# First layer norm split: batches 4 to 7 moved into attention iterations 0 and 1, with new staging buffers and a reordered prologue

A Trainium2 kernel in raw Bass, reviewed for correctness before it was run.

## The reference

~~~python
import numpy as np
import jax
import jax.numpy as jnp
def _softmax(x, axis=-1):
    return jax.nn.softmax(x, axis=axis)
def _gelu(x):
    return jax.nn.gelu(x, approximate=True)
def _silu(x):
    return jax.nn.silu(x)
def _sigmoid(x):
    return jax.nn.sigmoid(x)
def _layernorm(x, axis=-1, eps=1e-05):
    m = jnp.mean(x, axis=axis, keepdims=True)
    v = jnp.var(x, axis=axis, keepdims=True)
    return (x - m) / jnp.sqrt(v + eps)
def _scatter_add(tgt, idx, src, axis=0):
    return tgt.at[idx].add(src)
def _segment_sum(src, seg, n):
    return jax.ops.segment_sum(src, seg, n)
kernel_name = 'mk_adaln_d1_jaxref_r8_d9799a'
def setup_inputs(seed: int=0):
    np.random.seed(seed)
    _w = jnp.asarray
    def _L0_attn_setup():
        import math
        import jax, jax.numpy as jnp
        import numpy as np
        N_HEADS = 16
        D_KV = 64
        NUM_BUCKETS = 32
        MAX_DISTANCE = 128
        def _relative_position_bucket(relative_position, num_buckets=NUM_BUCKETS, max_distance=MAX_DISTANCE):
            num_buckets //= 2
            n = -relative_position
            ret = (n < 0).astype(jnp.int32) * num_buckets
            n = jnp.abs(n)
            max_exact = num_buckets // 2
            is_small = n < max_exact
            val_if_large = max_exact + (jnp.log(jnp.maximum(n, 1).astype(jnp.float32) / max_exact) / math.log(max_distance / max_exact) * (num_buckets - max_exact)).astype(jnp.int32)
            val_if_large = jnp.minimum(val_if_large, num_buckets - 1)
            return ret + jnp.where(is_small, n, val_if_large)
        key = jax.random.key(seed)
        ks = jax.random.split(key, 6)
        B, S, D = (2, 256, 128)
        scale = 0.02
        return {'x': jax.random.normal(ks[0], (B, S, D), dtype=jnp.float32), 'Wq': jax.random.normal(ks[1], (D, N_HEADS * D_KV), dtype=jnp.float32) * scale, 'Wk': jax.random.normal(ks[2], (D, N_HEADS * D_KV), dtype=jnp.float32) * scale, 'Wv': jax.random.normal(ks[3], (D, N_HEADS * D_KV), dtype=jnp.float32) * scale, 'Wo': jax.random.normal(ks[4], (N_HEADS * D_KV, D), dtype=jnp.float32) * scale, 'rel_emb': jax.random.normal(ks[5], (NUM_BUCKETS, N_HEADS), dtype=jnp.float32) * scale}
    _L0_attn_in = _L0_attn_setup()
    def _L0_ffn_setup():
        import jax, jax.numpy as jnp
        import numpy as np
        D_MODEL = 128
        HIDDEN = 512
        N_ROUTING = 2
        key = jax.random.key(seed)
        ks = jax.random.split(key, 10)
        s = 0.02
        x = jax.random.normal(ks[0], (4, 512, D_MODEL), dtype=jnp.float32)
        gate_w = jax.random.normal(ks[1], (N_ROUTING, D_MODEL), dtype=jnp.float32) * s
        w1 = jax.random.normal(ks[2], (N_ROUTING, D_MODEL, HIDDEN), dtype=jnp.float32) * s
        b1 = jax.random.normal(ks[3], (N_ROUTING, HIDDEN), dtype=jnp.float32) * s
        w2 = jax.random.normal(ks[4], (N_ROUTING, HIDDEN, D_MODEL), dtype=jnp.float32) * s
        b2 = jax.random.normal(ks[5], (N_ROUTING, D_MODEL), dtype=jnp.float32) * s
        sw1 = jax.random.normal(ks[6], (D_MODEL, HIDDEN), dtype=jnp.float32) * s
        sb1 = jax.random.normal(ks[7], (HIDDEN,), dtype=jnp.float32) * s
        sw2 = jax.random.normal(ks[8], (HIDDEN, D_MODEL), dtype=jnp.float32) * s
        sb2 = jax.random.normal(ks[9], (D_MODEL,), dtype=jnp.float32) * s
        return {'x': x, 'gate_w': gate_w, 'w1': w1, 'b1': b1, 'w2': w2, 'b2': b2, 'sw1': sw1, 'sb1': sb1, 'sw2': sw2, 'sb2': sb2}
    _L0_ffn_in = _L0_ffn_setup()
    _L0_c = _w((lambda *s: np.random.randn(*s).astype(np.float32) * 0.05)(8, 128))
    _L0_wmod = _w((lambda *s: np.random.randn(*s).astype(np.float32) * 0.05)(128, 6 * 128) * 128 ** (-0.5))
    _d = {'L0_attn_x': _L0_attn_in['x'], 'L0_attn_Wq': _L0_attn_in['Wq'], 'L0_attn_Wk': _L0_attn_in['Wk'], 'L0_attn_Wv': _L0_attn_in['Wv'], 'L0_attn_Wo': _L0_attn_in['Wo'], 'L0_attn_rel_emb': _L0_attn_in['rel_emb'], 'L0_ffn_gate_w': _L0_ffn_in['gate_w'], 'L0_ffn_w1': _L0_ffn_in['w1'], 'L0_ffn_b1': _L0_ffn_in['b1'], 'L0_ffn_w2': _L0_ffn_in['w2'], 'L0_ffn_b2': _L0_ffn_in['b2'], 'L0_ffn_sw1': _L0_ffn_in['sw1'], 'L0_ffn_sb1': _L0_ffn_in['sb1'], 'L0_ffn_sw2': _L0_ffn_in['sw2'], 'L0_ffn_sb2': _L0_ffn_in['sb2'], 'L0_c': _L0_c, 'L0_wmod': _L0_wmod}
    _x0 = _d['L0_attn_x']
    _d['L0_attn_x'] = jax.random.normal(jax.random.fold_in(jax.random.key(seed), 1), (8, 512, 128), dtype=_x0.dtype)
    del _x0
    return _d
def reference(L0_attn_x, L0_attn_Wq, L0_attn_Wk, L0_attn_Wv, L0_attn_Wo, L0_attn_rel_emb, L0_ffn_gate_w, L0_ffn_w1, L0_ffn_b1, L0_ffn_w2, L0_ffn_b2, L0_ffn_sw1, L0_ffn_sb1, L0_ffn_sw2, L0_ffn_sb2, L0_c, L0_wmod):
    def _L0_attn_ref(x, Wq, Wk, Wv, Wo, rel_emb):
        import math
        import jax, jax.numpy as jnp
        import numpy as np
        N_HEADS = 16
        D_KV = 64
        NUM_BUCKETS = 32
        MAX_DISTANCE = 128
        def _relative_position_bucket(relative_position, num_buckets=NUM_BUCKETS, max_distance=MAX_DISTANCE):
            num_buckets //= 2
            n = -relative_position
            ret = (n < 0).astype(jnp.int32) * num_buckets
            n = jnp.abs(n)
            max_exact = num_buckets // 2
            is_small = n < max_exact
            val_if_large = max_exact + (jnp.log(jnp.maximum(n, 1).astype(jnp.float32) / max_exact) / math.log(max_distance / max_exact) * (num_buckets - max_exact)).astype(jnp.int32)
            val_if_large = jnp.minimum(val_if_large, num_buckets - 1)
            return ret + jnp.where(is_small, n, val_if_large)
        B, S, D = x.shape
        H, Dk = (N_HEADS, D_KV)
        def shape(t):
            return t.reshape(B, S, H, Dk).transpose(0, 2, 1, 3)
        q = shape(x @ Wq)
        k = shape(x @ Wk)
        v = shape(x @ Wv)
        scores = jnp.einsum('bhqd,bhkd->bhqk', q, k)
        ctx_pos = jnp.arange(S)[:, None]
        mem_pos = jnp.arange(S)[None, :]
        rp_bucket = _relative_position_bucket(mem_pos - ctx_pos)
        position_bias = rel_emb[rp_bucket].transpose(2, 0, 1)[None]
        weights = jax.nn.softmax(scores + position_bias, axis=-1)
        context = jnp.einsum('bhqk,bhkd->bhqd', weights, v)
        context = context.transpose(0, 2, 1, 3).reshape(B, S, H * Dk)
        return context @ Wo
    def _L0_ffn_ref(x, gate_w, w1, b1, w2, b2, sw1, sb1, sw2, sb2):
        import jax, jax.numpy as jnp
        import numpy as np
        D_MODEL = 128
        HIDDEN = 512
        N_ROUTING = 2
        B, S, D = x.shape
        xf = x.reshape(-1, D)
        gate_scores = xf @ gate_w.T
        gate_probs = jax.nn.softmax(gate_scores, axis=-1)
        top1 = jnp.argmax(gate_probs, axis=-1)
        one_hot = jax.nn.one_hot(top1, N_ROUTING, dtype=xf.dtype)
        masked = xf[None, :, :] * one_hot.T[:, :, None]
        h = jax.nn.relu(jnp.einsum('end,edh->enh', masked, w1) + b1[:, None, :])
        expert_out = jnp.einsum('enh,ehd->end', h, w2) + b2[:, None, :]
        routing_output = expert_out.sum(axis=0)
        shared = jax.nn.relu(xf @ sw1 + sb1) @ sw2 + sb2
        return (routing_output + shared).reshape(B, S, D)
    x = L0_attn_x
    mod = (_silu(L0_c) @ L0_wmod).reshape(L0_c.shape[0], 6, 1, -1)
    sa, ca, ga, sb, cb, gb = (mod[:, 0], mod[:, 1], mod[:, 2], mod[:, 3], mod[:, 4], mod[:, 5])
    ga = (2 * (ga >= 0) - 1) * jnp.maximum(jnp.abs(ga), 0.25)
    gb = (2 * (gb >= 0) - 1) * jnp.maximum(jnp.abs(gb), 0.25)
    h = _layernorm(x, axis=-1) * (1 + ca) + sa
    x = x + ga * _L0_attn_ref(h, L0_attn_Wq, L0_attn_Wk, L0_attn_Wv, L0_attn_Wo, L0_attn_rel_emb)
    h = _layernorm(x, axis=-1) * (1 + cb) + sb
    x = x + gb * _L0_ffn_ref(h, L0_ffn_gate_w, L0_ffn_w1, L0_ffn_b1, L0_ffn_w2, L0_ffn_b2, L0_ffn_sw1, L0_ffn_sb1, L0_ffn_sw2, L0_ffn_sb2)
    return x
_drawn_inputs = setup_inputs
def setup_inputs(seed=0):
    import zlib
    import numpy as np
    out = dict(_drawn_inputs(seed))
    spreads = {}
    factors = {'L0_attn_Wq': 8.0,
     'L0_attn_Wk': 8.0,
     'L0_attn_Wv': 8.0,
     'L0_attn_Wo': 8.0,
     'L0_attn_rel_emb': 8.0,
     'L0_ffn_gate_w': 4.448,
     'L0_ffn_w1': 3.794,
     'L0_ffn_b1': 22.677,
     'L0_ffn_w2': 3.107,
     'L0_ffn_b2': 7.428,
     'L0_ffn_sw1': 3.837,
     'L0_ffn_sb1': 29.946,
     'L0_ffn_sw2': 3.105,
     'L0_ffn_sb2': 24.48}
    for name, (base, spread) in spreads.items():
        noise = np.random.default_rng([zlib.crc32(name.encode()), seed]).standard_normal(out[name].shape)
        drawn = base * np.exp(spread * noise) if base else spread * noise
        out[name] = jnp.asarray(drawn.astype(out[name].dtype))
    for name, factor in factors.items():
        out[name] = (out[name] * factor).astype(out[name].dtype)
    return out
~~~

## The kernel before

This version passed the check below.

Parts that the change does not touch are left out, as marked.

~~~python
from contextlib import ExitStack
import numpy as np
import concourse.bass as bass
from concourse import mybir
F32 = mybir.dt.float32
F16 = mybir.dt.float16
BF16 = mybir.dt.bfloat16
ALU = mybir.AluOpType
ACT = mybir.ActivationFunctionType
AXX = mybir.AxisListType.X
P = 128
B, S, D = 8, 512, 128
H, DK = 16, 64
TPB = S // P
TILES = B * TPB
PAIRS = H // 2
ITERS = B * PAIRS
RING = 3
UNROLL = 6
LOOPS = (ITERS - 4) // UNROLL
HID, EXPERTS = 512, 3
HC = HID // P
CHUNKS = EXPERTS * HC
EPS = 1e-5
BUCKETS, EXACT = 32, 8
FAR = 91
BAND = 2 * FAR + P - 2
OFFS = 2 * (FAR + P - 2) + 1
M_ROW = DK
M_SCALE = 32.0
FAR_ROW = M_ROW + 1
WQ, WK, WV, WO = 0, 1024, 2048, 3072
W1 = 4096
W2 = W1 + EXPERTS * HID
WCOLS = W2 + EXPERTS * HC * D
POOL_LO = (3,)
DVE_LO = (0, 1, 2)
# ... lines 38 to 65 left out
def adaln_program(nc, ins, consts, out):
    x_d = ins["L0_attn_x"].rearrange("b s d -> (b s) d").rearrange("(t p) d -> p t d", p=P)
    out_d = out.rearrange("b s d -> (b s) d").rearrange("(t p) d -> p t d", p=P)
    bias_scratch = nc.dram_tensor("bias_scratch", (P, H, OFFS), F32, kind="Internal").ap()
    ctx = ExitStack()
    with ctx:
        ctx.enter_context(nc.allow_non_contiguous_dma(reason="small transposed vectors"))
        def sb(name, shape, dt=F32):
            return ctx.enter_context(nc.sbuf_tensor(name, shape, dt))
        def sem(name):
            return ctx.enter_context(nc.semaphore(name))
        bank = [ctx.enter_context(nc.psum_tensor(f"bank{i}", [P, 512], F32)) for i in range(8)]
# ... lines 78 to 91 left out
        VP = DK + 2
# ... lines 93 to 121 left out
        gateT = sb("gateT", [P, 2])
        ones = sb("ones", [P, P])
        gate_hi = sb("gate_hi", [P, 2 * P], F16)
        gate_lo = sb("gate_lo", [P, 2 * P], F16)
        stats = sb("stats", [P, TILES * 6])
        mean_var = sb("mean_var", [P, TILES * 2])
        var_eps = sb("var_eps", [P, TILES])
        minus_half = sb("minus_half", [P, TILES])
        rstd = sb("rstd", [P, TILES])
        xn = [probs[:, 0:2 * S], pair_hi[:, :].bitcast(F32)]
        h32 = [probs[:, 2 * S:4 * S], pair_lo[:, :].bitcast(F32)]
        hid = probs[:, 0:4 * S]
        hid_lo = probs_lo[:, 0:4 * S]
        xm = probs_lo[:, 4 * S:8 * S]
        moe_T = ctx_n
        back_T = ctxT
        def mod_col(i, b):
            return mod[:, bass.ds(i * B + b, 1)]
        (tables_in, buckets_in, x0_in, x_in, c_in, rel_in, ffn_small_in, wq_in, wk_in, wv_in, wo_in, ffn_w_in, wmod_in,
         bias_out, bias_in, far_in, spread_a, spread_b, stored) = map(
# ... lines 142 to 168 left out
        PV, PROJ, TURN, WOUT = bank[4], bank[5], bank[6], bank[7]
# ... lines 170 to 176 left out
                    iteration(UNROLL * j + 2 + u, 2 + u)
            iteration(ITERS - 2, ITERS - 2)
            iteration(ITERS - 1, ITERS - 1)
        def batches(eng, experts):
            experts(0, 0)
            with eng.Fori(0, B // 2 - 1) as j:
                for u in range(2):
                    experts(2 * j + 1 + u, (1 + u) % 2)
            experts(B - 1, 1)
        def is_at(it, n):
            return isinstance(it, int) and it == n
        FIRST = 2 * P
        w_pieces = [(WQ, FIRST), (WK, FIRST), (WV, FIRST), (WQ + FIRST, 1024 - FIRST), (WK + FIRST, 1024 - FIRST),
                    (WV + FIRST, 1024 - FIRST), (WO, 1024), (W1, 1024), (W1 + 1024, 512), (W2, 1024), (W2 + 1024, 512)]
        w_piece_in = [(wq_in, 16), (wk_in, 16), (wv_in, 16), (wq_in, 16), (wk_in, 16), (wv_in, 16), (wo_in, 16)] + [
            (ffn_w_in, 64)] * 4
        ATTN_PIECES = 7
        def w_part(t, o, n):
            if o < WV:
# ... lines 196 to 206 left out
        def _(sp):
            def load(o, src, done):
                sp.dma_start(w_view(o, src), src).then_inc(done, 16)
            sp.dma_start(x[:, 0:S].rearrange("p (t d) -> p t d", d=D), x_d[:, 0:TPB, :]).then_inc(x0_in, 16)
            load(WQ, ins["L0_attn_Wq"], wq_in)
            load(WK, ins["L0_attn_Wk"], wk_in)
            sp.dma_start(wmod[:, :], ins["L0_wmod"]).then_inc(wmod_in, 16)
            load(WV, ins["L0_attn_Wv"], wv_in)
            BH = H // 4
# ... lines 216 to 219 left out
            def biases_in(k, pieces_out):
                sp.wait_ge(bias_out, 16 * pieces_out)
                toeplitz = bass.AP(tensor=bias_scratch.tensor,
                                   offset=bias_scratch.offset + k * BH * OFFS + P - 1,
                                   ap=[[H * OFFS - 1, P], [OFFS, BH], [1, BAND]])
                sp.dma_start(exp_bias[:, k * BH * BAND:(k + 1) * BH * BAND].rearrange("p (h c) -> p h c", h=BH),
                             toeplitz).then_inc(bias_in, 16)
            sp.wait_ge(bias_row, 1)
            biases_out(0)
            sp.dma_start(x[:, S:B * S].rearrange("p (t d) -> p t d", d=D), x_d[:, TPB:TILES, :]).then_inc(x_in, 16)
            biases_in(0, 1)
            load(WO, ins["L0_attn_Wo"].rearrange("(g p) n -> p g n", p=P), wo_in)
            def max_row_in(n, ring, hh):
                sp.wait_ge(mrow_done, 2 * n + hh + 1)
                o = slot(ring, hh)
                sp.dma_start(q_ext[M_ROW:M_ROW + 1, o:o + S].rearrange("o (t c) -> o t c", c=P),
                             max_row[:, hh * P:hh * P + P]).then_inc(mrow_in[hh], 16)
            def spread(dst, src, done):
                sp.dma_start(dst.rearrange("p (h c) -> p h c", h=2), src).then_inc(done, 16)
            def spread_q(n, ring):
                o = slot(ring, 0)
                sp.wait_ge(qkv_hi, 3 * n + 1)
                spread(q_hilo[0:DK, o:o + 2 * S], pair_hi[:, 0:S], spread_a)
                spread(q_ext[0:DK, o:o + 2 * S], pair_hi[:, 0:S], spread_b)
                sp.wait_ge(qkv_lo, 3 * n + 1)
                spread(q_hilo[DK:P, o:o + 2 * S], pair_lo[:, 0:S], spread_a)
            def spread_k(n, ring):
                o = slot(ring, 0)
                sp.wait_ge(qkv_hi, 3 * n + 2)
                spread(k_hihi[0:DK, o:o + 2 * S], pair_hi[:, S:2 * S], spread_a)
                spread(k_hihi[DK:P, o:o + 2 * S], pair_hi[:, S:2 * S], spread_a)
                sp.wait_ge(qkv_lo, 3 * n + 2)
                at = (((n + PAIRS) << 1) & (2 * PAIRS - 2)) << 9
                spread(k_lo[0:DK, bass.ds(at, 2 * S)], pair_lo[:, S:2 * S], spread_b)
            def iteration(it, i):
                max_row_in(it, i % RING, 1)
                if not is_at(it, ITERS - 2) and not is_at(it, ITERS - 1):
                    spread_q(it + 2, (i + 2) % RING)
                    spread_k(it + 2, (i + 2) % RING)
                if not is_at(it, ITERS - 1):
                    max_row_in(it + 1, (i + 1) % RING, 0)
                if is_at(it, 0):
                    for k in range(1, 4):
                        biases_in(k, 4)
                    load(W1, ins["L0_ffn_w1"].rearrange("e d h -> d e h"), ffn_w_in)
                    load(W1 + 1024, ins["L0_ffn_sw1"], ffn_w_in)
                    load(W2, ins["L0_ffn_w2"].rearrange("e (c p) d -> p (e c) d", p=P), ffn_w_in)
                    load(W2 + 1024, ins["L0_ffn_sw2"].rearrange("(c p) d -> p c d", p=P), ffn_w_in)
            sp.wait_ge(far_in, 16)
            spread_q(0, 0)
            spread_k(0, 0)
            max_row_in(0, 0, 0)
            spread_q(1, 1)
            spread_k(1, 1)
# ... lines 274 to 276 left out
            with sp.Fori(0, B) as b:
                sp.wait_ge(y_done, b + 1)
                sp.dma_start(out_d[:, bass.ds(b * TPB, TPB), :],
                             x[:, bass.ds(b * S, S)].rearrange("p (t d) -> p t d", d=D)).then_inc(stored, 16)
            sp.wait_ge(stored, 16 * B)
        @block.gpsimd
        def _(pool):
            pool.dma_start(relT[:, :], ins["L0_attn_rel_emb"].rearrange("n h -> h n")).then_inc(rel_in, 16)
            pool.dma_start(buckets[:, :], consts["buckets"]).then_inc(buckets_in, 16)
            pool.memset(minus_half[:, :], -0.5).then_inc(halves, 1)
            pool.memset(v_hi[:, :], 1.0).then_inc(ones_in_v, 1)
            pool.wait_ge(halves, 1)
            def first_rstd(b):
                o = b * TPB
                pool.wait_ge(ln[0]["eps"], b + 1)
                pool.tensor_tensor(rstd[:, o:o + TPB], var_eps[:, o:o + TPB], minus_half[:, 0:TPB],
                                   ALU.pow).then_inc(ln[0]["rstd"], 1)
            def first_lo(b):
                pool.wait_ge(ln[0]["hi"], b + 1)
                pool.tensor_tensor(hT_lo[:, b * S:b * S + S], h32[0][:, (b % 2) * S:(b % 2) * S + S],
                                   hT_hi[:, b * S:b * S + S], ALU.subtract).then_inc(ln[0]["lo"], 1)
            def second_rstd(b, par):
                s = ln[1]
                o = par * TPB
                pool.wait_ge(s["eps"], b + 1)
                pool.tensor_tensor(rstd[:, o:o + TPB], var_eps[:, o:o + TPB], minus_half[:, 0:TPB],
                                   ALU.pow).then_inc(s["rstd"], 1)
            def second_lo(b):
                s = ln[1]
                pool.wait_ge(s["hi"], b + 1)
                at = bass.ds(b * S, S)
                pool.tensor_tensor(hT_lo[:, at], h32[1][:, :], hT_hi[:, at], ALU.subtract).then_inc(s["lo"], 1)
            for b in range(3):
                first_rstd(b)
                if b == 1:
                    pool.dma_start(b1T[:, 0:2 * HC].rearrange("p (e c) -> p e c", e=2),
                                   ins["L0_ffn_b1"].rearrange("e (c p) -> p e c", p=P)).then_inc(ffn_small_in, 16)
                    pool.dma_start(b1T[:, 2 * HC:3 * HC],
                                   ins["L0_ffn_sb1"].rearrange("(c p) -> p c", p=P)).then_inc(ffn_small_in, 16)
                    pool.dma_start(b2T[:, 0:2], ins["L0_ffn_b2"].rearrange("e p -> p e")).then_inc(ffn_small_in, 16)
                    pool.dma_start(b2T[:, 2:3],
                                   ins["L0_ffn_sb2"].rearrange("(p o) -> p o", o=1)).then_inc(ffn_small_in, 16)
                    pool.dma_start(gateT[:, :], ins["L0_ffn_gate_w"].rearrange("e p -> p e")).then_inc(ffn_small_in, 16)
                    pool.memset(ones[:, :], 1.0).then_inc(ones_filled, 1)
                first_lo(b)
            first_rstd(3)
            for b in range(4, B):
                first_rstd(b)
                first_lo(b - 1)
            first_lo(B - 1)
            pool.wait_ge(w_lo_done, ATTN_PIECES)
            pool.memset(attn_T, 0.0).then_inc(summed, 1)
            pool.wait_ge(bias_in, 16)
            def numerators(n, hh):
                g2 = ((n & (PAIRS - 1)) * 2 + hh) * BAND
                for kt in range(TPB):
                    q0, q1, c0 = band_of(kt)
                    o = (hh * TPB + kt) * S
                    pool.wait_ge(exp_done, 8 * n + 4 * hh + kt + 1)
# ... lines 336 to 347 left out
            def add_pairs(m):
                y = attn_T[:, bass.ds(((m >> 2) & (B - 1)) * S, S)]
                pool.wait_ge(wout_read, m + 2)
                pool.wait_ge(summed, m + 1)
                pool.tensor_tensor(y, y, attn_part[:, :], ALU.add).then_inc(summed, 1)
            def iteration(it, i):
                if not is_at(it, 0) and not is_at(it, 1):
                    context_lo(it - 2)
                numerators(it, 0)
                if is_at(it, ITERS - 1):
                    second_rstd(0, 0)
                numerators(it, 1)
                if is_at(it, ITERS - 1):
                    second_lo(0)
                    context_lo(it - 1)
                if i % 2 == 1 and not is_at(it, 1):
                    add_pairs(it // 2 - 1 if isinstance(it, int) else (it >> 1) - 1)
                if is_at(it, 1):
                    pool.wait_ge(bias_in, 16 * 4)
            attention(pool, iteration)
            context_lo(ITERS - 1)
            add_pairs(ITERS // 2 - 1)
# ... lines 370 to 375 left out
        def _(act):
            act.dma_start(cT[:, 0:B], ins["L0_c"].rearrange("b d -> d b")).then_inc(c_in, 16)
            act.dma_start(tables[:, :], consts["tables"]).then_inc(tables_in, 16)
            act.dma_start(q_ext[DK:P, :].rearrange("p (s c) -> p s c", c=S),
# ... lines 380 to 382 left out
            act.activation(cT[:, B:2 * B], cT[:, 0:B], ACT.Exp, scale=-1.0).then_inc(silu, 1)
            def weights_hi(k):
                o, n = w_pieces[k]
                done, count = w_piece_in[k]
                act.wait_ge(done, count)
                act.activation(w_part(w_hi, o, n), w_source(o, n), ACT.Copy).then_inc(w_hi_done, 1)
            def first_modulate(b):
                s = ln[0]
                o = (b % 2) * S
                act.wait_ge(s["xT"], b + 1)
                if b >= 2:
                    act.wait_ge(s["lo"], b - 1)
                act.activation(h32[0][:, o:o + S], bank[b % 2][:, :], ACT.Identity,
                               bias=mod_col(0, b), scale=mod_col(1, b)).then_inc(s["h32"], 1)
                act.wait_ge(s["h32"], b + 1)
                act.activation(hT_hi[:, b * S:b * S + S], h32[0][:, o:o + S], ACT.Copy).then_inc(s["hi"], 1)
            def far_rows_of(g):
                o = g * 2 * S
                act.activation(k_lo[DK:P, o:o + 4 * S].rearrange("p (a c) -> p a c", c=P),
                               far_tile[DK:P, 2 * g * TPB:(2 * g + 4) * TPB].unsqueeze(2).to_broadcast(
                                   [DK, 4 * TPB, P]), ACT.Copy).then_inc(far_rows, 1)
            def modulate(b):
                s = ln[1]
                act.wait_ge(s["xT"], b + 1)
                if not is_at(b, 0):
                    act.wait_ge(s["lo"], b)
                act.activation(h32[1][:, :], PROJ[:, :], ACT.Identity,
                               bias=mod_col(3, b), scale=mod_col(4, b)).then_inc(s["h32"], 1)
            def modulated_hi(b):
                s = ln[1]
                act.wait_ge(s["h32"], b + 1)
                act.activation(hT_hi[:, bass.ds(b * S, S)], h32[1][:, :], ACT.Copy).then_inc(s["hi"], 1)
            def back_copy(b):
                act.wait_ge(summed, 1 + (b + 1) * (PAIRS // 2))
# ... lines 417 to 430 left out
            def exponentials(n, hh, kts):
                for kt in kts:
# ... lines 433 to 435 left out
                    act.wait_ge(scores_done, 8 * n + 4 * hh + kt + 1)
                    act.activation(probs[:, o:o + S], st_bank(kt)[:, :], ACT.Exp).then_inc(exp_done, 1)
            def pair_hi_part(n, k):
                act.wait_ge(proj_done, 3 * n + k + 1)
                if not (isinstance(n, int) and n == 0):
                    act.wait_ge(spread_a, 64 * n)
                    act.wait_ge(spread_b, 32 * n)
                act.activation(pair_hi[:, k * S:k * S + S], PROJ[:, :], ACT.Copy).then_inc(qkv_hi, 1)
            def v_hi_part(n, ring):
                act.wait_ge(proj_done, 3 * n + 3)
                o = ring * 2 * TPB * VP
# ... lines 447 to 457 left out
            def attn_part_out(m):
                act.wait_ge(wo_done, 2 * m + 2)
                act.wait_ge(summed, m + 1)
                act.activation(attn_part[:, :], WOUT[:, :], ACT.Copy,
                               scale=gates[:, bass.ds((m >> 2) & (B - 1), 1)]).then_inc(wout_read, 1)
            def iteration(it, i):
                project, rate = not is_at(it, ITERS - 2) and not is_at(it, ITERS - 1), not is_at(it, ITERS - 1)
                if not project:
                    for k in (7, 8) if rate else (9, 10):
                        weights_hi(k)
                exponentials(it, 0, (0, 1))
                if project:
                    pair_hi_part(it + 2, 0)
                exponentials(it, 0, (2, 3))
                max_row_out(it, 1)
                if project:
                    pair_hi_part(it + 2, 1)
                exponentials(it, 1, (0, 1))
                exponentials(it, 1, (2, 3))
                if i % 2 == 1 and not is_at(it, 1):
                    attn_part_out(it // 2 - 1 if isinstance(it, int) else (it >> 1) - 1)
                if rate:
                    max_row_out(it + 1, 0)
                else:
                    modulate(0)
                    modulated_hi(0)
                if project:
                    v_hi_part(it + 2, (i + 2) % RING)
                if not is_at(it, 0):
                    context_out(it - 1)
            pair_hi_part(0, 0)
            pair_hi_part(0, 1)
            first_modulate(1)
            weights_hi(3)
            act.wait_ge(ones_in_v, 1)
            v_hi_part(0, 0)
            weights_hi(4)
            weights_hi(5)
            act.wait_ge(far_step, 5)
            far_rows_of(0)
            max_row_out(0, 0)
            first_modulate(2)
            pair_hi_part(1, 0)
            weights_hi(6)
            pair_hi_part(1, 1)
            first_modulate(3)
            v_hi_part(1, 1)
            for b in range(4, B):
                first_modulate(b)
            for g in (2, 4, 6):
                far_rows_of(g)
            act.wait_ge(ln[0]["lo"], B)
            act.wait_ge(gates_ready, 1)
            attention(act, iteration)
            def experts(b, par):
                for c in range(CHUNKS):
                    if c == 1 and is_at(b, 0):
                        context_out(ITERS - 1)
                    if c == 3 and is_at(b, 0):
                        attn_part_out(ITERS // 2 - 1)
                    if c == 3 and not is_at(b, B - 1):
# ... lines 519 to 531 left out
                    act.activation(hid[:, (c % 4) * S:(c % 4) * S + S], bank[c % 2][:, :], ACT.Relu,
                                   bias=b1T[:, e * HC + c % HC:e * HC + c % HC + 1]).then_inc(hid_done, 1)
                act.wait_ge(down_done, CHUNKS * b + CHUNKS)
                if not is_at(b, 0):
                    act.wait_ge(moe_back, b)
                act.activation(moe_T[:, :], bank[2][:, :], ACT.Identity, bias=b2g[:, bass.ds(b, 1)],
                               scale=gates[:, bass.ds(4 * B + b, 1)]).then_inc(moe_done, 1)
            act.wait_ge(ffn_small_in, 16 * 5)
            act.wait_ge(ffn_ready, 1)
            batches(act, experts)
        @block.vector
        def _(dve):
            def first_stats(b):
                s = ln[0]
                for n in range(b * TPB, b * TPB + TPB):
# ... lines 547 to 552 left out
                dve.tensor_scalar(var_eps[:, o:o + TPB], mean_var[:, 2 * o + 1:2 * (o + TPB):2], EPS, None,
                                  ALU.add).then_inc(s["eps"], 1)
            def first_rows(b):
                s = ln[0]
                dve.wait_ge(s["rstd"], b + 1)
                if b >= 2:
                    dve.wait_ge(s["xT"], b - 1)
                for t in range(TPB):
                    n = b * TPB + t
                    o = (b % 2) * S + t * P
                    dve.tensor_scalar(xn[0][:, o:o + P], x[:, n * P:n * P + P], mean_var[:, 2 * n:2 * n + 1],
                                      rstd[:, n:n + 1], ALU.subtract, ALU.mult).then_inc(s["xn"], 1)
            def weights_lo(k):
                o, n = w_pieces[k]
                dve.wait_ge(w_hi_done, k + 1)
# ... lines 568 to 645 left out
            def row_stats(b, par):
                for t in range(TPB):
                    o = (par * TPB + t) * 6
                    dve.bn_stats(stats[:, o:o + 6], x[:, bass.ds(b * S + t * P, P)]).then_inc(ln[1]["stats"], 1)
            def variances(b, par):
                s = ln[1]
# ... lines 652 to 658 left out
            def normalise_rows(b, par):
                dve.wait_ge(ln[1]["rstd"], b + 1)
                for t in range(TPB):
                    n = par * TPB + t
                    dve.tensor_scalar(xn[1][:, t * P:t * P + P], x[:, bass.ds(b * S + t * P, P)],
                                      mean_var[:, 2 * n:2 * n + 1], rstd[:, n:n + 1], ALU.subtract,
                                      ALU.mult).then_inc(ln[1]["xn"], 1)
            def top(n, hh, t):
                if t == 0 and not (isinstance(n, int) and n == 0):
                    dve.wait_ge(topT_done, 2 * n - 1 + hh)
                dve.wait_ge(tops_done, 8 * n + 4 * hh + t + 1)
                dve.reduce_max(row_max[:, hh * TPB + t:hh * TPB + t + 1], s_bank(t)[:, :], AXX).then_inc(top_done, 1)
            def lo(n, hh, kt):
                if kt in POOL_LO:
                    return
                o = (hh * TPB + kt) * S
                dve.wait_ge(band_done, 8 * n + 4 * hh + kt + 1)
                dve.tensor_tensor(probs_lo[:, o:o + S], probs[:, o:o + S],
                                  probs[:, o:o + S].bitcast(BF16)[:, 1:2 * S:2], ALU.subtract).then_inc(lo_dve, 1)
            def pair_lo_part(n, k):
                dve.wait_ge(qkv_hi, 3 * n + k + 1)
                dve.tensor_tensor(pair_lo[:, k * S:k * S + S], PROJ[:, :], pair_hi[:, k * S:k * S + S],
                                  ALU.subtract).then_inc(qkv_lo, 1)
            def v_lo_part(n, ring):
                dve.wait_ge(qkv_hi, 3 * n + 3)
                o, ol = ring * 2 * TPB * VP, ring * 2 * TPB * DK
# ... lines 685 to 698 left out
            def iteration(it, i):
                project, rate = not is_at(it, ITERS - 2) and not is_at(it, ITERS - 1), not is_at(it, ITERS - 1)
                if not project:
                    for k in (7, 8) if rate else (9, 10):
                        weights_lo(k)
                if not project and rate:
                    expert_constants()
                top(it, 1, 0)
                top(it, 1, 1)
                if rate:
                    v_lo_part(it + 1, (i + 1) % RING)
                top(it, 1, 2)
                top(it, 1, 3)
                if not rate:
                    add_attention(0)
                    dve.wait_ge(resid, 1)
                    row_stats(0, 0)
                    dve.wait_ge(ln[1]["stats"], TPB)
                    variances(0, 0)
                if not is_at(it, 0):
# ... lines 719 to 721 left out
                for kt in DVE_LO:
                    lo(it, 0, kt)
                if not rate:
                    normalise_rows(0, 0)
                if rate:
                    top(it + 1, 0, 0)
                    top(it + 1, 0, 1)
                if project:
                    pair_lo_part(it + 2, 1)
                if rate:
                    top(it + 1, 0, 2)
                    top(it + 1, 0, 3)
                if not is_at(it, 0):
                    normalise(it - 1, 1)
                for kt in DVE_LO:
                    lo(it, 1, kt)
            far_constants()
            pair_lo_part(0, 0)
            dve.wait_ge(x_in, 16)
            first_stats(1)
            pair_lo_part(0, 1)
            first_rows(1)
            weights_lo(3)
            v_lo_part(0, 0)
            first_stats(2)
            for t in range(TPB):
                top(0, 0, t)
            first_rows(2)
            pair_lo_part(1, 0)
            weights_lo(4)
            first_stats(3)
            pair_lo_part(1, 1)
            first_rows(3)
            weights_lo(5)
            weights_lo(6)
            first_stats(4)
            for b in range(4, B):
                if b < B - 1:
                    first_stats(b + 1)
                first_rows(b)
            gates_from_mod()
            attention(dve, iteration)
            normalise(ITERS - 1, 0)
            normalise(ITERS - 1, 1)
            def mask(b, e):
                dve.wait_ge(gate_done, b + 1)
                for k, src in enumerate((hT_hi, hT_lo)):
                    o = (2 * e + k) * S
                    dve.scalar_tensor_tensor(xm[:, o:o + S], bank[3][:, :], 0.0, src[:, bass.ds(b * S, S)],
                                             ALU.is_gt if e == 1 else ALU.is_le, ALU.mult).then_inc(masked, 1)
            def block_output(b):
                dve.wait_ge(moe_back, b + 1)
                xb = x[:, bass.ds(b * S, S)]
                dve.tensor_tensor(xb, xb, bank[4][:, :], ALU.add).then_inc(y_done, 1)
            def experts(b, par):
                more = not is_at(b, B - 1)
                for c in range(CHUNKS):
# ... lines 779 to 781 left out
                    if c == 6 and more:
                        dve.wait_ge(ln[1]["stats"], (b + 2) * TPB)
                    dve.wait_ge(hid_done, CHUNKS * b + c + 1)
                    dve.tensor_tensor(hid_lo[:, o:o + S], hid[:, o:o + S],
# ... lines 786 to 802 left out
        def _(pe):
            pe.wait_ge(tables_in, 16)
            pe.wait_ge(rel_step, 2)
            pe.transpose(WOUT[0:BUCKETS, 0:H], relT[:, :], ident[0:H, 0:H]).then_inc(rel_turned, 1)
            pe.wait_ge(buckets_in, 16)
            pe.wait_ge(rel_step, 3)
            pe.matmul(TURN[0:H, 0:OFFS], rel[:, :], onehot, start=True, stop=True).then_inc(rel_mm, 1)
            pe.matmul(WOUT[:, 0:H], select, rel[:, :], start=True, stop=True).then_inc(rel_mm, 1)
            pe.wait_ge(wmod_in, 16)
            pe.wait_ge(silu, 4)
            for i in range(6):
                mm = pe.matmul(PROJ[:, i * B:i * B + B], wmod[:, i * D:i * D + D], cT[:, B:2 * B],
                               start=True, stop=True)
            mm.then_inc(mod_mm, 1)
            def first_turn(b):
                s = ln[0]
                if b >= 2:
                    pe.wait_ge(s["h32"], b - 1)
                pe.wait_ge(s["xn"], TPB * (b + 1))
                for t in range(TPB):
                    o = (b % 2) * S + t * P
                    mm = pe.transpose(bank[b % 2][:, t * P:t * P + P], xn[0][:, o:o + P], ident)
                mm.then_inc(s["xT"], 1)
            def turn_back(b, src):
                for t in range(TPB):
                    mm = pe.transpose(PROJ[:, t * P:t * P + P], src[:, t * P:t * P + P], ident)
                mm.then_inc(attn_back, 1)
            def turn_rows(b):
                pe.wait_ge(resid, b + 1)
                pe.wait_ge(ln[1]["xn"], TPB * b + TPB)
                for t in range(TPB):
                    mm = pe.transpose(PROJ[:, t * P:t * P + P], xn[1][:, t * P:t * P + P], ident)
                mm.then_inc(ln[1]["xT"], 1)
            first_turn(0)
            def q_or_k(n, w, count):
                b, g = (n >> 3) & (B - 1), n & (PAIRS - 1)
                if not (isinstance(n, int) and n == 0 and count == 0):
# ... lines 840 to 845 left out
            def v_proj(n):
# ... lines 847 to 849 left out
                for t in range(TPB):
# ... lines 851 to 854 left out
                    mm = pe.matmul(o, h_lo, wv_hi, start=False, stop=True)
                mm.then_inc(proj_done, 1)
            def rough_scores(n, ring, hh, t):
                idx = 8 * n + 4 * hh + t
                o = slot(ring, hh)
# ... lines 860 to 879 left out
            def turn_tops(n, hh):
# ... lines 881 to 886 left out
                else:
                    pe.wait_ge(mrow_done, 2 * n + 1)
                pe.transpose(TURN[0:TPB, 0:P], row_max[:, hh * TPB:hh * TPB + TPB], ident).then_inc(topT_done, 1)
            def attend(n, ring, hh):
                pe.wait_ge(lo_dve, (2 * n + hh + 1) * len(DVE_LO))
# ... lines 892 to 895 left out
                for t in range(TPB):
                    o = t * (DK + 1)
                    for kt in range(TPB):
# ... lines 899 to 904 left out
                        mm = pe.matmul(PV[:, o:o + DK + 1], probs_lo[:, pcol:pcol + P], vh, start=False,
                                       stop=kt == TPB - 1)
                mm.then_inc(pv_done, 1)
            def turn_context(n):
                pe.wait_ge(norm_done, 2 * n + 2)
# ... lines 910 to 915 left out
                for t in range(TPB):
                    mm = pe.transpose(TURN[:, t * P:t * P + P], ctx_n[:, t * P:t * P + P], ident)
                mm.then_inc(ctxT_done, 1)
            def out_product(n, odd):
                g = n & (PAIRS - 1)
                c_hi = ctxT[:, :].bitcast(BF16)[:, 1:2 * S:2]
                pe.wait_ge(ctx_lo, n + 1)
                if not odd:
                    pe.wait_ge(wout_read, (n >> 1) + 1)
                pe.matmul(WOUT[:, :], w_hi[:, bass.ds(WO + g * P, P)], c_hi, start=not odd, stop=False)
                pe.matmul(WOUT[:, :], w_lo[:, bass.ds(WO + g * P, P)], c_hi, start=False, stop=False)
                pe.matmul(WOUT[:, :], w_hi[:, bass.ds(WO + g * P, P)], ctxT_lo[:, :], start=False,
                          stop=odd).then_inc(wo_done, 1)
            def iteration(it, i):
# ... lines 930 to 935 left out
                rough_scores(it, ring, 1, 3)
                if project:
                    q_or_k(it + 2, WQ, 0)
                if last:
                    pe.wait_ge(summed, 1 + PAIRS // 2)
                    turn_back(0, attn_T[:, 0:S])
                scores(it, ring, 0, 2)
                scores(it, ring, 0, 3)
                turn_tops(it, 1)
                if rate:
                    rough_scores(nxt, nring, 0, 0)
                    rough_scores(nxt, nring, 0, 1)
                if after:
                    attend(it - 1, (i - 1) % RING, 1)
                if project:
                    q_or_k(it + 2, WK, 1)
                if after and not is_at(it, 1):
                    out_product(it - 2, odd=i % 2 == 1)
                scores(it, ring, 1, 0)
# ... lines 955 to 962 left out
                    rough_scores(nxt, nring, 1, 0)
                    rough_scores(nxt, nring, 1, 1)
                if last:
                    turn_rows(0)
                attend(it, ring, 0)
                if project:
                    v_proj(it + 2)
                if after:
                    turn_context(it - 1)
            pe.wait_ge(ln[0]["lo"], 1)
            pe.wait_ge(mod_out, 1)
            pe.wait_ge(w_lo_done, 2)
            q_or_k(0, WQ, 0)
            q_or_k(0, WK, 1)
            first_turn(1)
            pe.wait_ge(w_lo_done, 3)
            v_proj(0)
            for t in range(TPB):
                rough_scores(0, 0, 0, t)
            pe.wait_ge(bias_row, 1)
            turn_tops(0, 0)
            first_turn(2)
            q_or_k(1, WQ, 0)
            q_or_k(1, WK, 1)
            first_turn(3)
            v_proj(1)
            rough_scores(0, 0, 1, 0)
            rough_scores(0, 0, 1, 1)
            for b in range(4, B):
                first_turn(b)
            pe.wait_ge(ln[0]["h32"], B)
            pe.wait_ge(ln[0]["lo"], B)
            pe.wait_ge(w_lo_done, ATTN_PIECES)
            pe.wait_ge(wout_read, 1)
            pe.wait_ge(far_in, 16)
            pe.wait_ge(far_rows, 4)
            attention(pe, iteration)
            def up(b, c):
                e = (2, 0, 1)[c // HC]
                w = W1 + e * HID + (c % HC) * P
                if e == 2:
                    x_hi, x_lo = hT_hi[:, bass.ds(b * S, S)], hT_lo[:, bass.ds(b * S, S)]
                else:
                    x_hi, x_lo = xm[:, 2 * e * S:2 * e * S + S], xm[:, (2 * e + 1) * S:(2 * e + 2) * S]
                    if c % HC == 0:
# ... lines 1008 to 1030 left out
            def gate(b):
                pe.wait_ge(ln[1]["lo"], b + 1)
                if not is_at(b, 0):
                    pe.wait_ge(masked, 4 * b)
                for e in range(2):
# ... lines 1036 to 1039 left out
                    mm = pe.matmul(bank[3][:, :], g_hi, h_lo, start=False, stop=e == 1)
                mm.then_inc(gate_done, 1)
            def turn_moe(b):
                pe.wait_ge(moe_done, b + 1)
# ... lines 1044 to 1047 left out
                for t in range(TPB):
                    mm = pe.transpose(bank[4][:, t * P:t * P + P], moe_T[:, t * P:t * P + P], ident)
                mm.then_inc(moe_back, 1)
            def experts(b, par):
                more = not is_at(b, B - 1)
# ... lines 1053 to 1078 left out
_INS = ['L0_attn_x', 'L0_attn_Wq', 'L0_attn_Wk', 'L0_attn_Wv', 'L0_attn_Wo', 'L0_attn_rel_emb', 'L0_ffn_gate_w',
        'L0_ffn_w1', 'L0_ffn_b1', 'L0_ffn_w2', 'L0_ffn_b2', 'L0_ffn_sw1', 'L0_ffn_sb1', 'L0_ffn_sw2', 'L0_ffn_sb2',
        'L0_c', 'L0_wmod']
def kernel(**inputs):
# ... lines 1083 to 1086 left out
    for name in _INS:
        a = np.ascontiguousarray(inputs[name])
        arrays[f"in_{name}"] = a
        ins[name] = nc.dram_tensor(f"in_{name}", a.shape, mybir.dt.from_np(a.dtype), kind="ExternalInput").ap()
    for name, a in shape_constants().items():
        arrays[f"const_{name}"] = a
        consts[name] = nc.dram_tensor(f"const_{name}", a.shape, mybir.dt.from_np(a.dtype), kind="ExternalInput").ap()
    out = nc.dram_tensor("out_y", (B, S, D), F32, kind="ExternalOutput").ap()
# ... lines 1095 to 1098 left out
~~~

## The change

The change shortens the serial prologue by running the first layer norm only for batches 0 to 3 before attention. Batches 4 to 7 are normalised, transposed, modulated and split inside iterations 0 and 1. Their transposes go through the idle `WOUT` bank. The staging tiles `xn[0]` and `h32[0]` move from `probs` to the not yet loaded FFN part of `w_raw`, and the FFN weight loads are held until the last `lo`. The remaining prologue is re-interleaved so that pair 1's projections overlap pair 0's first scores.

~~~diff
--- before.py
+++ after.py
@@ -127,10 +127,10 @@
         mean_var = sb("mean_var", [P, TILES * 2])
         var_eps = sb("var_eps", [P, TILES])
         minus_half = sb("minus_half", [P, TILES])
         rstd = sb("rstd", [P, TILES])
-        xn = [probs[:, 0:2 * S], pair_hi[:, :].bitcast(F32)]
-        h32 = [probs[:, 2 * S:4 * S], pair_lo[:, :].bitcast(F32)]
+        xn = [w_raw[:, W1:W1 + 2 * S], pair_hi[:, :].bitcast(F32)]
+        h32 = [w_raw[:, W1 + 2 * S:W1 + 4 * S], pair_lo[:, :].bitcast(F32)]
         hid = probs[:, 0:4 * S]
         hid_lo = probs_lo[:, 0:4 * S]
         xm = probs_lo[:, 4 * S:8 * S]
         moe_T = ctx_n
@@ -182,8 +182,11 @@
             with eng.Fori(0, B // 2 - 1) as j:
                 for u in range(2):
                     experts(2 * j + 1 + u, (1 + u) % 2)
             experts(B - 1, 1)
+        FIRST_LN = 4
+        def ln_bank(b):
+            return bank[b % 2] if b < FIRST_LN else WOUT
         def is_at(it, n):
             return isinstance(it, int) and it == n
         FIRST = 2 * P
         w_pieces = [(WQ, FIRST), (WK, FIRST), (WV, FIRST), (WQ + FIRST, 1024 - FIRST), (WK + FIRST, 1024 - FIRST),
@@ -260,8 +263,10 @@
                     max_row_in(it + 1, (i + 1) % RING, 0)
                 if is_at(it, 0):
                     for k in range(1, 4):
                         biases_in(k, 4)
+                if is_at(it, 1):
+                    sp.wait_ge(ln[0]["lo"], B)
                     load(W1, ins["L0_ffn_w1"].rearrange("e d h -> d e h"), ffn_w_in)
                     load(W1 + 1024, ins["L0_ffn_sw1"], ffn_w_in)
                     load(W2, ins["L0_ffn_w2"].rearrange("e (c p) d -> p (e c) d", p=P), ffn_w_in)
                     load(W2 + 1024, ins["L0_ffn_sw2"].rearrange("(c p) d -> p c d", p=P), ffn_w_in)
@@ -305,26 +310,28 @@
                 s = ln[1]
                 pool.wait_ge(s["hi"], b + 1)
                 at = bass.ds(b * S, S)
                 pool.tensor_tensor(hT_lo[:, at], h32[1][:, :], hT_hi[:, at], ALU.subtract).then_inc(s["lo"], 1)
-            for b in range(3):
-                first_rstd(b)
-                if b == 1:
-                    pool.dma_start(b1T[:, 0:2 * HC].rearrange("p (e c) -> p e c", e=2),
-                                   ins["L0_ffn_b1"].rearrange("e (c p) -> p e c", p=P)).then_inc(ffn_small_in, 16)
-                    pool.dma_start(b1T[:, 2 * HC:3 * HC],
-                                   ins["L0_ffn_sb1"].rearrange("(c p) -> p c", p=P)).then_inc(ffn_small_in, 16)
-                    pool.dma_start(b2T[:, 0:2], ins["L0_ffn_b2"].rearrange("e p -> p e")).then_inc(ffn_small_in, 16)
-                    pool.dma_start(b2T[:, 2:3],
-                                   ins["L0_ffn_sb2"].rearrange("(p o) -> p o", o=1)).then_inc(ffn_small_in, 16)
-                    pool.dma_start(gateT[:, :], ins["L0_ffn_gate_w"].rearrange("e p -> p e")).then_inc(ffn_small_in, 16)
-                    pool.memset(ones[:, :], 1.0).then_inc(ones_filled, 1)
-                first_lo(b)
+            first_rstd(0)
+            pool.dma_start(b1T[:, 0:2 * HC].rearrange("p (e c) -> p e c", e=2),
+                           ins["L0_ffn_b1"].rearrange("e (c p) -> p e c", p=P)).then_inc(ffn_small_in, 16)
+            pool.dma_start(b1T[:, 2 * HC:3 * HC],
+                           ins["L0_ffn_sb1"].rearrange("(c p) -> p c", p=P)).then_inc(ffn_small_in, 16)
+            pool.dma_start(b2T[:, 0:2], ins["L0_ffn_b2"].rearrange("e p -> p e")).then_inc(ffn_small_in, 16)
+            pool.dma_start(b2T[:, 2:3], ins["L0_ffn_sb2"].rearrange("(p o) -> p o", o=1)).then_inc(ffn_small_in, 16)
+            pool.dma_start(gateT[:, :], ins["L0_ffn_gate_w"].rearrange("e p -> p e")).then_inc(ffn_small_in, 16)
+            pool.memset(ones[:, :], 1.0).then_inc(ones_filled, 1)
+            first_lo(0)
+            first_rstd(1)
+            first_rstd(2)
+            first_lo(1)
             first_rstd(3)
-            for b in range(4, B):
-                first_rstd(b)
-                first_lo(b - 1)
-            first_lo(B - 1)
+            first_rstd(4)
+            first_lo(2)
+            first_rstd(5)
+            first_rstd(6)
+            first_lo(3)
+            first_rstd(7)
             pool.wait_ge(w_lo_done, ATTN_PIECES)
             pool.memset(attn_T, 0.0).then_inc(summed, 1)
             pool.wait_ge(bias_in, 16)
             def numerators(n, hh):
@@ -355,9 +362,13 @@
                     context_lo(it - 2)
                 numerators(it, 0)
                 if is_at(it, ITERS - 1):
                     second_rstd(0, 0)
+                if is_at(it, 0) or is_at(it, 1):
+                    first_lo(FIRST_LN + 2 * it)
                 numerators(it, 1)
+                if is_at(it, 0) or is_at(it, 1):
+                    first_lo(FIRST_LN + 2 * it + 1)
                 if is_at(it, ITERS - 1):
                     second_lo(0)
                     context_lo(it - 1)
                 if i % 2 == 1 and not is_at(it, 1):
@@ -391,9 +402,9 @@
                 o = (b % 2) * S
                 act.wait_ge(s["xT"], b + 1)
                 if b >= 2:
                     act.wait_ge(s["lo"], b - 1)
-                act.activation(h32[0][:, o:o + S], bank[b % 2][:, :], ACT.Identity,
+                act.activation(h32[0][:, o:o + S], ln_bank(b)[:, :], ACT.Identity,
                                bias=mod_col(0, b), scale=mod_col(1, b)).then_inc(s["h32"], 1)
                 act.wait_ge(s["h32"], b + 1)
                 act.activation(hT_hi[:, b * S:b * S + S], h32[0][:, o:o + S], ACT.Copy).then_inc(s["hi"], 1)
             def far_rows_of(g):
@@ -469,8 +480,10 @@
                 if project:
                     pair_hi_part(it + 2, 0)
                 exponentials(it, 0, (2, 3))
                 max_row_out(it, 1)
+                if is_at(it, 0) or is_at(it, 1):
+                    first_modulate(FIRST_LN + 2 * it)
                 if project:
                     pair_hi_part(it + 2, 1)
                 exponentials(it, 1, (0, 1))
                 exponentials(it, 1, (2, 3))
@@ -484,30 +497,29 @@
                 if project:
                     v_hi_part(it + 2, (i + 2) % RING)
                 if not is_at(it, 0):
                     context_out(it - 1)
+                if is_at(it, 0) or is_at(it, 1):
+                    first_modulate(FIRST_LN + 2 * it + 1)
             pair_hi_part(0, 0)
+            weights_hi(3)
             pair_hi_part(0, 1)
-            first_modulate(1)
-            weights_hi(3)
+            weights_hi(4)
             act.wait_ge(ones_in_v, 1)
             v_hi_part(0, 0)
-            weights_hi(4)
-            weights_hi(5)
+            first_modulate(1)
+            pair_hi_part(1, 0)
             act.wait_ge(far_step, 5)
             far_rows_of(0)
+            weights_hi(5)
+            pair_hi_part(1, 1)
             max_row_out(0, 0)
             first_modulate(2)
-            pair_hi_part(1, 0)
+            v_hi_part(1, 1)
             weights_hi(6)
-            pair_hi_part(1, 1)
             first_modulate(3)
-            v_hi_part(1, 1)
-            for b in range(4, B):
-                first_modulate(b)
             for g in (2, 4, 6):
                 far_rows_of(g)
-            act.wait_ge(ln[0]["lo"], B)
             act.wait_ge(gates_ready, 1)
             attention(act, iteration)
             def experts(b, par):
                 for c in range(CHUNKS):
@@ -704,8 +716,10 @@
                 if not project and rate:
                     expert_constants()
                 top(it, 1, 0)
                 top(it, 1, 1)
+                if is_at(it, 0) or is_at(it, 1):
+                    first_rows(FIRST_LN + 2 * it)
                 if rate:
                     v_lo_part(it + 1, (i + 1) % RING)
                 top(it, 1, 2)
                 top(it, 1, 3)
@@ -727,8 +741,10 @@
                     top(it + 1, 0, 0)
                     top(it + 1, 0, 1)
                 if project:
                     pair_lo_part(it + 2, 1)
+                if is_at(it, 0) or is_at(it, 1):
+                    first_rows(FIRST_LN + 2 * it + 1)
                 if rate:
                     top(it + 1, 0, 2)
                     top(it + 1, 0, 3)
                 if not is_at(it, 0):
@@ -739,27 +755,28 @@
             pair_lo_part(0, 0)
             dve.wait_ge(x_in, 16)
             first_stats(1)
             pair_lo_part(0, 1)
+            first_stats(2)
+            v_lo_part(0, 0)
+            weights_lo(3)
             first_rows(1)
-            weights_lo(3)
-            v_lo_part(0, 0)
-            first_stats(2)
-            for t in range(TPB):
-                top(0, 0, t)
+            weights_lo(4)
+            top(0, 0, 0)
+            top(0, 0, 1)
+            pair_lo_part(1, 0)
+            top(0, 0, 2)
+            top(0, 0, 3)
+            first_stats(3)
             first_rows(2)
-            pair_lo_part(1, 0)
-            weights_lo(4)
-            first_stats(3)
             pair_lo_part(1, 1)
+            weights_lo(5)
+            first_stats(4)
             first_rows(3)
-            weights_lo(5)
             weights_lo(6)
-            first_stats(4)
-            for b in range(4, B):
-                if b < B - 1:
-                    first_stats(b + 1)
-                first_rows(b)
+            first_stats(5)
+            first_stats(6)
+            first_stats(7)
             gates_from_mod()
             attention(dve, iteration)
             normalise(ITERS - 1, 0)
             normalise(ITERS - 1, 1)
@@ -815,14 +832,18 @@
                                start=True, stop=True)
             mm.then_inc(mod_mm, 1)
             def first_turn(b):
                 s = ln[0]
-                if b >= 2:
+                if b == FIRST_LN:
+                    pe.wait_ge(wout_read, 1)
+                elif b > FIRST_LN:
+                    pe.wait_ge(s["h32"], b)
+                elif b >= 2:
                     pe.wait_ge(s["h32"], b - 1)
                 pe.wait_ge(s["xn"], TPB * (b + 1))
                 for t in range(TPB):
                     o = (b % 2) * S + t * P
-                    mm = pe.transpose(bank[b % 2][:, t * P:t * P + P], xn[0][:, o:o + P], ident)
+                    mm = pe.transpose(ln_bank(b)[:, t * P:t * P + P], xn[0][:, o:o + P], ident)
                 mm.then_inc(s["xT"], 1)
             def turn_back(b, src):
                 for t in range(TPB):
                     mm = pe.transpose(PROJ[:, t * P:t * P + P], src[:, t * P:t * P + P], ident)
@@ -941,8 +962,10 @@
                     turn_back(0, attn_T[:, 0:S])
                 scores(it, ring, 0, 2)
                 scores(it, ring, 0, 3)
                 turn_tops(it, 1)
+                if is_at(it, 0) or is_at(it, 1):
+                    first_turn(FIRST_LN + 2 * it)
                 if rate:
                     rough_scores(nxt, nring, 0, 0)
                     rough_scores(nxt, nring, 0, 1)
                 if after:
@@ -968,35 +991,39 @@
                 if project:
                     v_proj(it + 2)
                 if after:
                     turn_context(it - 1)
+                if is_at(it, 0) or is_at(it, 1):
+                    first_turn(FIRST_LN + 2 * it + 1)
+                if is_at(it, 1):
+                    pe.wait_ge(ln[0]["h32"], B)
+                    pe.wait_ge(ln[0]["lo"], B)
+                    pe.wait_ge(far_rows, 4)
             pe.wait_ge(ln[0]["lo"], 1)
             pe.wait_ge(mod_out, 1)
             pe.wait_ge(w_lo_done, 2)
             q_or_k(0, WQ, 0)
             q_or_k(0, WK, 1)
-            first_turn(1)
             pe.wait_ge(w_lo_done, 3)
             v_proj(0)
-            for t in range(TPB):
-                rough_scores(0, 0, 0, t)
+            q_or_k(1, WQ, 0)
+            first_turn(1)
+            rough_scores(0, 0, 0, 0)
+            rough_scores(0, 0, 0, 1)
+            q_or_k(1, WK, 1)
+            rough_scores(0, 0, 0, 2)
+            rough_scores(0, 0, 0, 3)
             pe.wait_ge(bias_row, 1)
             turn_tops(0, 0)
             first_turn(2)
-            q_or_k(1, WQ, 0)
-            q_or_k(1, WK, 1)
-            first_turn(3)
             v_proj(1)
             rough_scores(0, 0, 1, 0)
             rough_scores(0, 0, 1, 1)
-            for b in range(4, B):
-                first_turn(b)
-            pe.wait_ge(ln[0]["h32"], B)
-            pe.wait_ge(ln[0]["lo"], B)
+            first_turn(3)
+            pe.wait_ge(ln[0]["h32"], FIRST_LN)
             pe.wait_ge(w_lo_done, ATTN_PIECES)
-            pe.wait_ge(wout_read, 1)
             pe.wait_ge(far_in, 16)
-            pe.wait_ge(far_rows, 4)
+            pe.wait_ge(far_rows, 1)
             attention(pe, iteration)
             def up(b, c):
                 e = (2, 0, 1)[c // HC]
                 w = W1 + e * HID + (c % HC) * P
~~~

## The check

The check is the build for the chip, then a run in the instruction-level simulator with its race detector on. The run must end, and the outputs must be finite and agree with the reference within bounds. The ways it can end:

A. it passes
B. a data race: two accesses to the same memory (SBUF, PSUM or DRAM) that nothing orders, a PSUM bank conflict among them
C. a semaphore race: a wait that different increments can meet, or an increment or clear that is not ordered with a wait and can change what the wait sees
D. deadlock or hang: instructions wait on each other for ever, whether the build finds the cycle, the simulator stops, or the run times out
E. NaN or inf turns up in an output or on the way
F. wrong values: finite, but they differ from the reference by more than the check allows
G. a read of memory that was never written or still holds another tile's data, or an access out of bounds
H. the build refuses the kernel: no space, an operand or instruction that the hardware rules do not allow, or a check of the builder such as low-precision accumulation
I. the chip stops the program with an error

## The review, before the run

**Staging in `w_raw`.** `xn[0]` takes columns 4096–5119 and `h32[0]` takes 5120–6143, inside `WCOLS` = 7168. The FFN loads overwrite them only after `sp.wait_ge(ln[0]["lo"], B)`. Eight `lo` increments imply every `hi`, `h32`, `xT` and `xn` step, so the DVE writes, PE reads, ACT accesses and Pool reads are all finished. `attn_T` is memset after `w_lo_done >= 7`, so it probably overlays columns 0–4095, which is disjoint.

**Staging slots.** `first_rows(b)` waits `xT >= b-1`. `first_modulate(b)` waits `lo >= b-1`. Both cover reuse two batches later. Batches 4 and 5 need `lo` 3 and 4 from Pool's prologue. Batches 6 and 7 need 5 and 6 from Pool's iteration 0.

**`probs`.** Dropping ACT's `wait_ge(ln[0]["lo"], B)` is safe, because `probs` no longer holds `xn` or `h32`.

**`WOUT`.** Batch 4 waits `wout_read >= 1`. Batches 5 to 7 wait `h32 >= b`, so the preceding modulate has read the bank. `out_product` is skipped in iterations 0 and 1, and PE waits `h32 >= 8` at the end of iteration 1. `attn_part_out` is also skipped there, so the `wout_read` counts stay as they were.

**Banks 0 and 1.** Only batches 0 to 3 use them, and PE waits `h32 >= FIRST_LN` before attention. The old prologue already mixed rough scores with those transposes, so the rough scores use other banks.

**Far rows.** `far_rows_of(0)` fills 4S columns of `k_lo`, which is pairs 0 and 1. PE needs those in iterations 0 and 1 and waits for 1. Pair 2 comes at iteration 2, after `far_rows >= 4`.

**Prologue cycles.**
- `q_or_k(1, WQ, 0)` overwrites `PROJ` after `v_lo_part(0, 0)`, which now comes before `first_rows(1)`.
- Rough scores 0 and 1 are issued before `q_or_k(1, WK, 1)`. Tops 0 and 1 come before `pair_lo_part(1, 0)`, which frees `PROJ`.
- `pair_hi_part(1, 0)` needs only pair 0's spreads (64 and 32). SP issues these before `max_row_in(0, 0, 0)`.
- Pair 1's spreads follow `max_row_out(0, 0)`. Nothing ahead of it waits for them.
- Pair 1 uses weight columns 128–255, inside the first 256-column pieces. Pieces 3 to 6 are complete before iteration 0 through `w_lo_done >= 7`.
- Pool's `first_rstd(3)` follows `first_lo(1)`, which needs only modulate 1. Stats 4 comes before rows 3, and stats 5 to 7 need nothing from Pool.

**Iteration cycles.**
- In iteration 0, DVE rows 4 lead to PE turn 4, ACT modulate 4 and Pool `first_lo(4)`. Pool has by then finished `numerators(0, 0)`, which DVE and PE need.
- Turn 5 follows `v_proj(2)`, and modulate 5 follows `v_hi_part(2)`. Both lie after the work they depend on.
- In iteration 1, Pool's `first_lo(7)` follows `numerators(1, 1)`. Those exponentials come from scores PE issued before its closing wait.
- ACT's modulate 7 follows `context_out(0)`, and PE issues `turn_context(0)` before `first_turn(7)`.
- SP reaches its `lo >= 8` wait after spreading pair 3 and after `max_row_in(2, …, 0)`. Iteration 1 therefore lacks nothing from SP, and the bias loads were issued in iteration 0.

**Counts.** `qkv_hi`, `qkv_lo`, `proj_done`, `w_hi_done`, `w_lo_done`, `eps`, `rstd` and `xn` all keep their old increment order. `ffn_w_in` still totals 64. Every new call uses integer `it`, guarded by `is_at`, so none lands in the dynamic loop.

**Numerics.** The arithmetic and dtypes are unchanged. `hT` for batch 1 is first needed at n = 8, projected in iteration 6, after PE has waited `lo >= 8`.

**Least trust.** The least certain point is the hidden allocation lines. A prologue scratch overlaid on `w_raw[:, W1:]` would collide with `xn[0]`. The old SP order gives no sign of one, since the FFN loads carried no wait of their own.

Chances: A 85%, B 5%, C 1%, D 4%, E 1%, F 2%, G 1%, H 1%, I 0%.

Forecast: A

## The result

The version passed the check.

## Which parts matter

Each of these was run through the same check:

- the change without its part at lines 309 to 395 (from `for b in range(3):`) of the kernel before: failed with a data race ("PsumBankConflict: PSUM bank conflict (core 0): Activation READ(bank0) and the earlier PE WRITE(bank0) both use PSUM bank 0, partitions 0-31, and nothing orders them: the earlier instruction is PE instruction #92 and engine Activation is only synchronized with PE instructions through #86. Two engines may not access one 2048-byte PSUM bank within the same 32-partition quadrant at the same time, reads included and whether or not their bytes overlap (here partitions 0-127 on PE and 0-127 on Activation): the bank is one single-ported RAM per partition and the")
- the change without its part at lines 824 to 972 (from `mm = pe.transpose(bank[b % 2][:, t * P:t * P + P], xn[0][:, o:o + P], `) of the kernel before: deadlocked ("DeadlockException: Deadlock detected! / simulate(): machine quiescent with 26 timeline(s) still parked — deadlock: /   core 0 I-1427: parked on SemWait { wait: SyncWait { sync_type: semaphore, id: 143, ant_name: Some("ln0_xT"), wait_mode: sem_ge_imm, wait_value: Some(5), wait_reg: None }, receive_overhead_ns: 4 }")
- the change without its part at lines 977 to 998 (from `first_turn(1)`) of the kernel before: deadlocked ("DeadlockException: Deadlock detected! / simulate(): machine quiescent with 37 timeline(s) still parked — deadlock: /   core 0 I-1375: parked on SemWait { wait: SyncWait { sync_type: semaphore, id: 156, ant_name: Some("proj_done"), wait_mode: sem_ge_imm, wait_value: Some(3), wait_reg: None }, receive_overhead_ns: 8 }")

## Why

The run passed, so every ordering the race detector follows was present. Three runs with a part left out show which parts carry weight. The rest below is by reading.

**PE's prologue order matches the new DVE and ACT order.** Without the part from `first_turn(1)`, the run deadlocked with a wait on `proj_done` for 3 parked.
- PE then has `first_turn(1)` before `v_proj(0)`. It waits `pe.wait_ge(s["xn"], TPB * (b + 1))`, which is 8.
- DVE now runs `v_lo_part(0, 0)` before `first_rows(1)`, which supplies increments 5 to 8. `v_lo_part` waits `qkv_hi` for 3.
- ACT's third `qkv_hi` increment comes from `v_hi_part(0, 0)`, which waits `act.wait_ge(proj_done, 3 * n + 3)`, again 3.
- The third `proj_done` increment comes from `v_proj(0)`, behind `first_turn(1)` on PE.

So PE waits for DVE, DVE for ACT and ACT for PE. In the passing version `v_proj(0)` and `q_or_k(1, WQ, 0)` come before `first_turn(1)`, and the chain runs in one direction.

**Writer and reader agree on `WOUT`.** The part at lines 309 to 395 holds ACT's change to `ln_bank(b)` and Pool's split. Without it the check reported a `PsumBankConflict` on bank 0 between an ACT read and a PE write. ACT then reads `bank[b % 2]` for batches 4 to 7 while PE transposes into bank 7. The `xT` wait orders nothing PE writes to bank 0 later. The message names no batch, but only the batch 4 and 6 reads of bank 0 differ from the passing code.

Pool's old order would also fail by reading (not run alone). Its prologue would wait in `first_lo(5)`. That needs `first_turn(5)`, which PE places after `attend(it, ring, 0)`, and the probabilities for `attend` come through Pool's later numerators.

**PE must issue turns 4 to 7.** Without the part at lines 824 to 972 `xT` stops at 4, and the run deadlocked on `ln0_xT` for 5. ACT's `first_modulate(4)` makes that wait in iteration 0. DVE's `first_rows(6)` also waits for 5, and the message does not name the engine.

**Reuse of one bank.** `elif b > FIRST_LN` waits `s["h32"]` for `b`, so the previous batch has been read. The old `b - 1` suits two alternating banks. With `WOUT` alone that count would not by itself cover ACT's read of the batch before (not run). For batch 5 another chain covers it by reading: `first_rows(5)` follows `pair_lo_part(2, 1)`, which waits `qkv_hi` for 8, and ACT gives that in `pair_hi_part(2, 1)`, behind `first_modulate(4)`.

At iteration 2, `out_product(0, ...)` waits `wout_read` for 1, which batch 4 already required. That count does not order it after the last modulate. `pe.wait_ge(ln[0]["h32"], B)` at the end of iteration 1 does, and the `lo` wait beside it implies the same. The removal of either was not run.

**Staging in `w_raw`.** SP waits `sp.wait_ge(ln[0]["lo"], B)` before the FFN loads. That count comes after all eight `hi` steps, and so after every use of the staging. The block also moved to iteration 1. In iteration 0 the same wait would hold back pair 1's second-head row maxima (`max_row_in` with `hh` = 1 in iteration 1), and the scores that use them lie ahead of `first_turn(7)` on PE. By reading that is a deadlock (not run).

**Not settled.** No run isolates the SP wait, the `far_rows` split, the `h32` waits or Pool's order. The bodies of `scores` and the bank helpers and part of `numerators` are left out, so their part in these chains is inferred.

## On a chip

A simulator pass leaves open the chip's `Exp` accuracy: the Trainium skill's page "ScalarE: Activation LUTs" measures errors of up to 165 ULP, and nothing shown says how closely the simulator's `Exp` follows the chip's. Whether the shorter prologue saves time on the chip is also open, since no timing is shown.

## The review in hindsight

The forecast was right. The deciding step was to follow each `first_*` call through DVE, PE, ACT and Pool in code order, together with the two counts that guard shared storage: "Eight `lo` increments imply every `hi`, `h32`, `xT` and `xn` step" for `w_raw`, and "PE waits `h32 >= 8` at the end of iteration 1" for `WOUT`. The second also noted that the `wout_read` counts stay as they were.

One real gap: on the prologue it noted that `v_lo_part(0, 0)` "now comes before `first_rows(1)`", but used this only to free `PROJ`. It did not take the next step, that `first_turn(1)` on PE must then follow `v_proj(0)`. The run without that part deadlocked with the `proj_done` wait of this chain parked, so it deserved a line of its own. The review likewise did not say why Pool's last three `first_lo` calls had to leave the prologue.

The place of least trust, a hidden overlay on `w_raw[:, W1:]`, produced no fault in the run. The remark that `attn_T` "probably overlays columns 0–4095" was a guess about lines left out, and nothing shown confirms it.

## What to carry to other kernels

When work is reordered on one engine's queue, trace the semaphore chain around every engine that feeds it: new DVE and ACT orders with the old PE order deadlocked here. When a result moves to another PSUM bank, change the writer and the reader together, since a reader left on the old bank gave a bank conflict here. The Trainium skill's page "PSUM — Partial Sum Buffer" says the hardware does not arbitrate such conflicts, so an access by a second engine to the same bank and quadrant must be ordered by semaphores after the last use.
